# A change to a kernel

A Trainium2 kernel in raw Bass. Each change is traced through the code before it is run; then its result is given, and at the end why.

## The inputs

From the reference program:

~~~python
kernel_name = 'mk_cond_resid_d4_seqx_r2_0bb943'
~~~

The reference program's inputs, by name, type and shape:

~~~text
x: float32 [8, 512, 512]
fside_BxSxS_0: float32 [8, 512, 512]
itok_B_18_1004: int32 [8]
itok_B_0_5: int32 [8]
itok_B_0_8: int32 [8]
itok_B_0_3: int32 [8]
L0_cond_Wq: float32 [512, 512]
L0_cond_bq: float32 [512]
L0_cond_Wk: float32 [512, 512]
L0_cond_bk: float32 [512]
L0_cond_Wv: float32 [512, 512]
L0_cond_bv: float32 [512]
L0_cond_Wo: float32 [512, 512]
L0_cond_bo: float32 [512]
L0_cond_b_prev: float32 [1, 1, 512]
L0_cond_b_self: float32 [1, 1, 512]
L1_cond_braak_embed: float32 [6, 512]
L2_cond_W1: float32 [10, 512, 128]
L2_cond_b1: float32 [10, 128]
L2_cond_W2: float32 [10, 128, 512]
L2_cond_b2: float32 [10, 512]
L2_cond_gamma: float32 [10, 512]
L2_cond_beta: float32 [10, 512]
L3_cond_lora_A: float32 [4, 16, 512]
L3_cond_lora_B: float32 [4, 512, 16]
L3_cond_lang_embed: float32 [4, 512]
~~~

## The kernel

This version passes the check below. Parts that the changes do not touch are left out, as marked.

~~~python
from contextlib import ExitStack
import concourse.bass as bass
from concourse import mybir
F32 = mybir.dt.float32
F16 = mybir.dt.float16
I32 = mybir.dt.int32
ALU = mybir.AluOpType
ACT = mybir.ActivationFunctionType
AX_X = mybir.AxisListType.X
B, S, D = 8, 512, 512
H, DH = 16, 32
P = 128
NT = S // P
ND = D // P
NG, NJ = H // 4, 4
NSTEP = NG * NT
STAGES, LANGS, A, RLANGS, RANK = 6, 10, 128, 4, 16
SCALE = 1.0 / float(DH) ** 0.5
# ... lines 19 to 25 left out
DMAS_PER_STACK = 3 * NJ * 16
LOW_ROW = 32
LR = 32
NROWS = LOW_ROW + H
def order_mid(tail, head):
    adapters = []
# ... lines 32 to 42 stand in the diff
        return [("PART", n, step) for n in range(PARTS - 1)] + [step]
    slots = [("IN", NT), ("IN", NT + 1), ("PART", 0, ("K", 0)), ("IN", NT + 2), ("PART", 1, ("K", 0)),
             ("IN", NT + 3), ("K", 0)] + parts(("Q", 0)) + parts(("KS", 0))
    for g in range(1, NG):
        slots += parts(("K", g)) + parts(("Q", g)) + parts(("KS", g))
    for kind in ("VS", "V"):
        for n in range(NG):
            slots += parts((kind, n))
# ... lines 51 to 56 stand in the diff
        out += later.get(i, [])
        if maxima and i >= opens[maxima[0][1]]:
            out.append(maxima.pop(0))
        elif not maxima and not rows:
            out.append(("MROW",))
            rows = True
            late = i + PARTS
        if adapters:
            out += [a for a in (adapters.pop(0),) if a]
        if rows and not sums and i >= late and not adapters:
# ... lines 67 to 87 stand in the diff
    def give(bank, step):
        uses[bank].append(step)
    n = m = 0
    for step in order_mid(False, True):
        if step[0] == "IN":
            give((1, 3)[step[1] % 2], step)
        elif step[0] in ("Q", "K", "KS", "VS", "V"):
# ... lines 95 to 99 left out
        elif step[0] in ("MROW", "SROW"):
            give({"MROW": 4, "SROW": 6}[step[0]], step)
    for g in range(NG):
        give(3, ("SELF", g))
# ... lines 104 to 112 left out
    ring = {"X1T": (0, 1), "P1T": (0, 1), "S1": (2, 3), "PV1": (4, 6), "NIN": NIN_BANKS}
    for t in range(NT):
        give((4, 6)[t // 2], ("WO", t))
    for step in ORDER_L1:
        if step[0] in ring:
            give(ring[step[0]][step[1] % len(ring[step[0]])], step)
    for step in order_mid(True, False):
        if step[0] not in ("NORM", "SCALE", "SQ"):
            give(2, step)
    where = {step: (k, c) for k, steps in uses.items() for c, step in enumerate(steps)}
    return where, {k: len(steps) for k, steps in uses.items()}
WHERE, USES = plan_banks()
# ... lines 125 to 132 stand in the diff
               ("X3T", 1), ("SQ", 2), ("ADP", 3), ("LOW", 1), ("SQ", 3)] + norm[2]
            + [("LORA", 0), ("LORA", 1), ("SCALE", 2), ("X3T", 2), ("SCALE", 3), ("LOW", 2), ("X3T", 3),
               ("LORA", 2), ("LOW", 3), ("LORA", 3)])
def plan_last():
    order = [step for step in order_last() if step in WHERE and step[0] != "WO"]
    skip = [step for step in WHERE if step in order or step[0] == "NIN"]
    count = {k: (B - 1) * USES[k] + BEFORE[k] + min([WHERE[step][1] for step in skip if WHERE[step][0] == k]
                                                  + [USES[k]]) for k in USES}
    where = {}
    for step in order:
        k = ADAPTER_BANKS[step[1]] if step in ADAPTER_STEPS else WHERE[step][0]
        where[step] = (k, count[k])
        count[k] += 1
    return where
ADAPTER_STEPS = set(order_mid(True, False))
BEFORE = {k: NIN_BANKS.count(k) + (k == 2) for k in USES}
LAST = plan_last()
def build_program(nc, x, f, len_, stage_, lang_, rlang_, Wq, bq, Wk, bk, Wv, bv, Wo, bo, b_prev, b_self,
                  embed, W1, b1, W2, b2, gamma, beta, lora_A, lora_B, lang_embed, out):
    ctx = ExitStack()
    with ctx:
        def sb(name, shape, dt=F32):
            return ctx.enter_context(nc.sbuf_tensor(name, shape, dt))
        def sem(name):
            return ctx.enter_context(nc.semaphore(name))
# ... lines 158 to 163 stand in the diff
        bias_k = sb("bias_k", [P, NG])
        bias_ks = sb("bias_ks", [P, NG])
        bo_rows = sb("bo_rows", [P, D])
        head_cols = sb("head_cols", [P, NG, H])
        head_rows = sb("head_rows", [NROWS, NG, P], F16)
        tiles_in = sb("tiles_in", [P, NT, D])
        xT = sb("xT", [P, 2, ND, S], F16)
        fT = sb("fT", [P, 2, ND, S], F16)
        f16 = sb("f16", [P, 2, NT, D], F16)
        qk32 = sb("qk32", [P, 3, S])
        half = sb("half", [P, 2, 4, S], F16)
        prod = sb("prod", [P, S])
        KQ = sb("KQ", [P, NJ, NG, 2, S], F16)
        V = sb("V", [P, NT, D])
        vsT = sb("vsT", [P, NG, S])
        nmx = sb("nmx", [P, NT, H])
        esum = sb("esum", [P, NT, H])
        self2 = sb("self2", [H, 2, S])
        norms16 = sb("norms16", [NROWS, 2, S], F16)
        shift = sb("shift", [H, S], F16)
        big = sb("big", [P, 2, NJ, S])
        t1 = sb("t1", [P, S])
        t2 = sb("t2", [P, S])
        x1 = sb("x1", [P, NT, D])
        ecol = sb("ecol", [P, NT + ND * LR])
        q1 = sb("q1", [P, 2, D])
        q1T = sb("q1T", [P, 2, 2, ND, P], F16)
        p1_both = sb("p1_both", [P, 2, 2, S])
        nmax = sb("nmax", [P, 2])
        rsum = sb("rsum", [P, 2])
        rrec = sb("rrec", [P, NT])
# ... lines 195 to 214 left out
        p1T = p1_both[:, 1].bitcast(F16).rearrange("p a (h k n) -> p a h k n", h=2, k=NT)
# ... lines 216 to 223 left out
        mask16 = half[0:B, 0, 0, :]
        mask_dram = nc.dram_tensor("mask_rows", (B, S), F16, kind="Internal").ap()
# ... lines 226 to 230 left out
            if isinstance(b, int) and b == B - 1 and step in LAST:
                return LAST[step]
            k, c = WHERE[step]
            return k, b * USES[k] + (BEFORE[k] + c)
# ... lines 235 to 240 stand in the diff
        def wait_full(eng, step, b):
            k, c = place(step, b)
            eng.wait_ge(full[k], c + 1)
        def wait_read(eng, step, b):
            k, c = place(step, b)
            eng.wait_ge(free[k], c + 1)
        def done(step, b=0):
            return full[place(step, b)[0]]
        def read(step, b=0):
            return free[place(step, b)[0]]
# ... lines 251 to 255 left out
        consts = sem("consts")
# ... lines 257 to 267 left out
        mask_out = sem("mask_out")
        tile_in = [sem(f"tile_in{n}") for n in range(NT)]
        in_hi = sem("in_hi")
        f_hi = sem("f_hi")
        f_lo = sem("f_lo")
        qk_hi = sem("qk_hi")
        qk_lo = sem("qk_lo")
        stacked = [sem(f"stacked{g}") for g in range(NG)]
# ... lines 276 to 296 left out
        q1_done = sem("q1_done")
# ... lines 298 to 301 left out
        rec1 = sem("rec1")
# ... lines 303 to 320 left out
        def hi_lo(eng, out_ap, left, right, first=True, last=True, part=None):
            pairs = [(l[lh], r[rh]) for l, r in zip(left, right) for lh, rh in ((0, 0), (1, 0), (0, 1))]
            each = len(pairs) // PARTS
            at = range(len(pairs)) if part is None else range(part * each, (part + 1) * each)
            for n in at:
                mm = eng.matmul(out_ap, pairs[n][0], pairs[n][1], start=(first and n == 0),
                                stop=(last and n == len(pairs) - 1))
            return mm
        @block.gpsimd
        def _(eng):
            eng.memset(ident[:, :], 0.0).then_inc(consts, 1)
# ... lines 332 to 337 stand in the diff
                for g in range(NG):
                    v = head_rows32[:, g, :].rearrange("h (j d) -> h j d", j=NJ)
                    eng.wait_ge(sel_ready, 1 + NG * n + g)
                    eng.affine_select(out=v, in_=v, compare_op=ALU.not_equal, fill=1.0 / RS, base=-g - low,
                                      pattern=[[-NG, NJ], [0, DH]], channel_multiplier=1).then_inc(sel_ready, 1)
            eng.wait_ge(sel_ready, 1 + 2 * NG)
            eng.iota(kpos, pattern=[[1, S]], base=0, channel_multiplier=0,
                     allow_small_or_imprecise_dtypes=True).then_inc(sel_ready, 1)
            eng.wait_ge(sel_ready, 2 + 2 * NG)
            eng.memset(KQ[MASK_ROW:P, :, :, 1, :], BIG).then_inc(stack_rows, 1)
# ... lines 348 to 367 stand in the diff
                            wait_read(eng, ("ADP", t - 2), i)
                        else:
                            wait_used(eng, NSTEP - 1, i)
                        if t == 0:
                            eng.wait_ge(par_in, i * 96 + 96)
                        wait_read(eng, ("PV1", t), i)
                        eng.tensor_tensor(xb[:, t % 2, :], x1[:, t, :], b2r[:, :], ALU.add).then_inc(xb_done, 1)
                    elif step[0] == "NORM" and step[2] == 0:
                        for t in (step[1], step[1] + 1):
                            wait_full(eng, ("X2T", t), i)
                            eng.wait_ge(xb_done, i * NT + t + 1)
                            eng.tensor_tensor(x1[:, t, :], x1[:, t, :], br[:, :], ALU.add).then_inc(xg_done, 1)
                    elif step[0] == "SCALE":
                        t = step[1]
                        eng.wait_ge(normed, i * NT + t + 1)
                        eng.tensor_tensor(y[:, t % 2, :], y[:, t % 2, :], gr[:, :], ALU.mult).then_inc(scaled, 1)
                        eng.wait_ge(scaled, i * NT + t + 1)
                        eng.wait_ge(xg_done, i * NT + t + 1)
                        eng.tensor_tensor(x1[:, t, :], y[:, t % 2, :], x1[:, t, :], ALU.add).then_inc(x3_done, 1)
            def add_bo(i):
                eng.wait_ge(x_in, i * 16 + 16)
# ... lines 389 to 394 stand in the diff
                mid(True, True, i)
            add_bo(B - 1)
            mid(True, False, B - 1, [step for step in order_last() if step in ADAPTER_STEPS])
        @block.sync
        def _(eng):
# ... lines 400 to 402 left out
            def load_tile(n, b):
                src = x if n < NT else f
                t = n % NT
                if isinstance(b, int):
                    rows = src[b, t * P:(t + 1) * P, :]
                else:
                    rows = src[bass.ds(b, 1), t * P:(t + 1) * P, :].rearrange("a p n -> (a p) n")
                eng.dma_start(tiles_in[:, t, :], rows).then_inc(tile_in[t], 16)
            def whole(src, b):
                if isinstance(b, int):
                    return src[b].rearrange("(t p) n -> p t n", p=P)
                return src[bass.ds(b, 1), :, :].rearrange("a (t p) n -> p (a t) n", p=P)
            def mid(tail, head, i, order=None):
                b = i + 1 if tail else i
                for step in order or order_mid(tail, head):
                    if step[0] == "HALF":
                        g, k = step[2], int(step[1] == "K")
                        if g == 0 and k:
                            row = mask_dram[bass.ds(b, 1), :] if tail else mask_dram[b:b + 1, :]
                            if tail:
# ... lines 423 to 425 left out
                            eng.dma_start(KQ[MASK_ROW:MASK_ROW + 1, :, :, 0, :].rearrange("o j g n -> o (j g) n"),
                                          row.to_broadcast([H, S]).rearrange("(o h) n -> o h n", o=1)
                                          ).then_inc(mask_in, 16)
                        if not k:
                            eng.wait_ge(qk_lo, b * 2 * NG + 2 * g + 2)
                            for r, parts in enumerate((slice(0, 3, 2), slice(1, 3), slice(0, 4, 3))):
                                for j in range(NJ):
                                    eng.dma_start(KQ[r * DH:(r + 1) * DH, j, g, :, :],
                                                  half[j * DH:(j + 1) * DH, g % 2, parts, :]
                                                  ).then_inc(stacked[g], 16)
# ... lines 436 to 439 left out
                    elif step[0] == "LORA":
# ... lines 441 to 446 left out
                        eng.dma_start(dst, x1[:, t, :]).then_inc(stored, 16)
            def params(i):
# ... lines 449 to 452 left out
                eng.dma_start(x1[:, :, :], whole(x, i)).then_inc(x_in, 16)
# ... lines 454 to 464 left out
                for dst, src in ((b2r, b2), (gr, gamma), (br, beta)):
                    eng.dma_start(dst[:, :], src[bass.ds(lang, 1), :].to_broadcast([P, D])).then_inc(par_in, 16)
# ... lines 467 to 470 left out
            def swap_tiles(i):
                for n in range(NT):
                    wait_full(eng, ("NIN", n), i)
                    load_tile(n + NT, i + 1)
            def prefetch(i):
                for t in range(NT):
                    eng.wait_ge(f_lo, i * NT + t + 1)
                    load_tile(t, i + 1)
            load_weight(0)
            for n, v in enumerate((bq, bk, bv, b_self, b_prev)):
                flat = v if len(v.shape) == 1 else v.rearrange("a c n -> (a c n)")
# ... lines 482 to 488 left out
            eng.dma_start(bo_rows[:, :], bo.rearrange("(a n) -> a n", a=1).to_broadcast([P, D])).then_inc(bo_in, 16)
            swap_tiles(-1)
            eng.wait_ge(mask_made, 1)
            eng.dma_start(mask_dram, mask16).then_inc(mask_out, 16)
# ... lines 493 to 496 left out
            eng.wait_ge(mask_out, 16)
# ... lines 498 to 510 left out
        def _(eng):
            def weight_high(n):
                eng.wait_ge(w_in[n % 2], 16 * (n // 2 + 1))
                eng.activation(w_hi[:, W_ORDER[n], :, :], stage32[n % 2], ACT.Copy, scale=WS).then_inc(w_hi_done, 1)
            def take_high(step, b, big_t):
                n = step[1] % NT
                wait_full(eng, step, b)
                eng.activation(big_t[:, 0, :, n * P:(n + 1) * P], bank(step)[:, :].rearrange("p (t n) -> p t n", t=ND),
                               ACT.Copy).then_inc(in_hi, 1)
            def mid(tail, head, i, order=None):
                b = i + 1 if tail else i
                for step in order or order_mid(tail, head):
# ... lines 523 to 530 stand in the diff
                        if k and g >= 1:
                            eng.wait_ge(qk_lo, b * 2 * NG + 2 * g - 1)
                        elif k and tail:
                            eng.wait_ge(qk_lo, b * 2 * NG - 1)
                        elif not k and g >= 2:
                            eng.wait_ge(qk_lo, b * 2 * NG + 2 * g - 2)
                            wait_read(eng, ("KS", g - 2), b)
                        elif not k and tail:
                            eng.wait_ge(qk_lo, i * 2 * NG + 2 * NG - 2 + 2 * g)
                            wait_read(eng, ("KS", NG - 2 + g), i)
                        eng.activation(qk32[:, 2 if k else g % 2, :], bank(step, i)[:, :], ACT.Identity,
                                       bias=(bias_k if k else bias_q)[:, g:g + 1],
                                       scale=1.0 / WS if k else SCALE / WS).then_inc(read(step, i), 1)
                    elif kind == "VS":
                        wait_full(eng, step, b)
                        eng.activation(vsT[:, step[1], :], bank(step, i)[:, :], ACT.Copy, scale=1.0 / WS
                                       ).then_inc(read(step, i), 1)
                    elif kind == "V":
                        wait_full(eng, step, b)
                        eng.activation(V[:, step[1], :], bank(step, i)[:, :], ACT.Copy, scale=1.0 / WS
                                       ).then_inc(read(step, i), 1)
                    elif kind == "SMAX":
# ... lines 553 to 559 left out
                        ins.then_inc(read(step, i), 1)
                    elif kind == "NEG":
                        wait_full(eng, ("SELF", NG - 1), b)
                        if tail:
                            eng.wait_ge(norms_done, b)
                        for t in range(NT):
                            op = eng.activation(self2[:, 0, t * P:(t + 1) * P], lone[3][t * DH:t * DH + H, 0:P],
                                                ACT.Copy, scale=-1.0)
                        op.then_inc(read(("SELF", 0)), NG)
# ... lines 569 to 571 left out
                    elif kind == "X2T":
                        t = step[1]
                        wait_full(eng, step, i)
                        eng.activation(x2T[:, t % 2, :], bank(step, i)[:, :], ACT.Copy).then_inc(read(step, i), 1)
                    elif kind == "HID":
# ... lines 577 to 580 left out
                        eng.activation(hT[:, t % 2, :], bank(step, i)[:, 0:P], ACT.Relu, bias=b1c[:, :]
                                       ).then_inc(read(step, i), 1)
                    elif kind == "SQ":
# ... lines 584 to 587 left out
                    elif kind == "X3T":
                        t = step[1]
                        wait_full(eng, step, i)
                        eng.activation(x3T[:, t % 2, :], bank(step, i)[:, :], ACT.Copy).then_inc(read(step, i), 1)
                    elif kind == "LOW":
                        t = step[1]
                        wait_full(eng, step, i)
                        eng.activation(lowT[:, t % 2, :], bank(step, i)[:, 0:P], ACT.Identity,
                                       bias=ident[:, RANK:RANK + 1]
                                       ).then_inc(read(step, i), 1)
            def attention(i):
                wait_free(eng, ("NORMS", 0), i)
                for n in range(NSTEP):
# ... lines 601 to 603 left out
                    for u in range(2):
                        step = ("ST", g, k, u)
                        wait_full(eng, step, i)
                        eng.activation(big[:, n % 2, 2 * u:2 * u + 2, :], bank(step)[:, :, :], ACT.Exp
                                       ).then_inc(read(step), 1)
                wait_full(eng, ("PREPB",), i)
                eng.activation(lowB[:, :], lone[2][:, :], ACT.Copy).then_inc(read(("PREPB",)), 1)
                wait_full(eng, ("PREPA",), i)
                eng.activation(ecol[:, :], lone[3][:, 0:NT + ND * LR], ACT.Copy).then_inc(read(("PREPA",)), 1)
            def layer1(i, head, order=ORDER_L1):
                for step in order:
                    kind = step[0]
                    t = step[-1]
                    if kind == "NIN" and head:
                        take_high(step, i, xT)
                    elif kind == "X1T":
                        wait_full(eng, step, i)
                        eng.activation(q1T[:, t % 2, 0, :, :], bank(step, i)[:, :].rearrange("p (t n) -> p t n", t=ND),
                                       ACT.Copy).then_inc(q1_hi, 1)
                    elif kind == "WO":
# ... lines 624 to 627 left out
                        eng.activation(q1[:, t % 2, :], x1[:, t, :], ACT.Identity, bias=ecol[:, t:t + 1]
                                       ).then_inc(q1_done, 1)
                    elif kind == "S1":
                        eng.wait_ge(max1, i * NT + t + 1)
                        if t >= 2:
                            wait_full(eng, ("P1T", t - 2), i)
                        eng.activation(p1[:, t % 2, :], bank(step, i)[:, :], ACT.Exp, bias=nmax[:, t % 2:t % 2 + 1],
                                       accum_out=rsum[:, t % 2:t % 2 + 1]).then_inc(read(step, i), 1)
                    elif kind == "P1T":
                        wait_full(eng, step, i)
                        if t >= 2:
                            wait_full(eng, ("PV1", t - 2), i)
                        eng.activation(p1T[:, t % 2, 0, :, :], bank(step, i)[:, :].rearrange("p (t n) -> p t n", t=NT),
                                       ACT.Copy, scale=PS).then_inc(p1_hi, 1)
            weight_high(0)
            for n in range(NT):
                take_high(("NIN", n), -1, xT)
# ... lines 645 to 659 left out
        def _(eng):
# ... lines 661 to 663 left out
            eng.wait_ge(consts, 3)
# ... lines 665 to 675 left out
            eng.tensor_scalar(mask16, kpos, lens_f[:, 0:1], -BIG, ALU.is_ge, ALU.mult).then_inc(mask_made, 1)
            def weight_low(n):
                eng.wait_ge(w_hi_done, n + 1)
                eng.scalar_tensor_tensor(out=w_lo[:, W_ORDER[n], :, :], in0=stage32[n % 2], scalar=WS,
                                         in1=w_hi[:, W_ORDER[n], :, :], op0=ALU.mult, op1=ALU.subtract
# ... lines 681 to 684 left out
            def biases():
# ... lines 686 to 688 left out
                eng.tensor_tensor(bias_k[:, :], of_k[:, 1, :], cols[:, 4:8], ALU.add).then_inc(bias_done, 1)
                eng.tensor_tensor(t2[:, 0:4], pair[6][:, 1, 0:NG], cols[:, 0:4], ALU.add).then_inc(sums_done, 1)
                eng.tensor_tensor(t2[:, 4:8], of_k[:, 0, :], cols[:, 4:8], ALU.add).then_inc(sums_done, 1)
                eng.wait_ge(sums_done, 2)
                eng.tensor_scalar(bias_q[:, :], t2[:, 0:4], SCALE, None, ALU.mult).then_inc(bias_done, 1)
                eng.tensor_scalar(bias_ks[:, :], t2[:, 4:8], WS, None, ALU.mult).then_inc(bias_done, 1)
            def take_low(step, b, big_t, high_count):
                n = step[1] % NT
                at = slice(n * P, (n + 1) * P)
# ... lines 698 to 703 stand in the diff
                base = i * (NT // 2 * NEWTON) + t // 2 * NEWTON
                each = NEWTON // (NORM_PIECES - 1)
                for n in range(piece * each, min(piece * each + each, NEWTON)):
                    if n == 0:
# ... lines 708 to 710 left out
                    if n == 0:
                        op = eng.tensor_scalar(var, st[:, :, 2], 1.0 / D, EPS, ALU.mult, ALU.add)
                    elif n == 1:
                        op = eng.tensor_scalar(c_int, si[:, :, 3], 1, None, ALU.logical_shift_right)
                    elif n == 2:
                        op = eng.tensor_scalar(r_int, c_int, -1, 0x5F3759DF, ALU.mult, ALU.add)
                    elif n % 4 == 3:
                        op = eng.tensor_tensor(c, r, r, ALU.mult)
                    elif n % 4 == 0:
                        op = eng.tensor_tensor(c, c, var, ALU.mult)
                    elif n % 4 == 1:
                        op = eng.tensor_scalar(c, c, -0.5, 1.5, ALU.mult, ALU.add)
                    else:
                        op = eng.tensor_tensor(r, r, c, ALU.mult)
                    op.then_inc(newton, 1)
                if piece == NORM_PIECES - 1:
                    eng.wait_ge(newton, base + NEWTON)
                    for n in range(2):
                        eng.tensor_scalar(y[:, n, :], y[:, n, :], st[:, n, 1:2], st[:, n, 4:5], ALU.add, ALU.mult
                                          ).then_inc(normed, 1)
            def mid(tail, head, i, order=None):
                b = i + 1 if tail else i
                for step in order or order_mid(tail, head):
# ... lines 734 to 748 stand in the diff
                        if g >= 1:
                            wait_full(eng, ("SELF", g - 1), b)
                        elif tail:
                            wait_full(eng, ("SELF", NG - 1), i)
                        eng.scalar_tensor_tensor(out=prod[:, :], in0=bank(step, i)[:, :], scalar=bias_ks[:, g:g + 1],
                                                 in1=qk32[:, g % 2, :], op0=ALU.add, op1=ALU.mult
                                                 ).then_inc(read(step, i), 1)
# ... lines 756 to 763 left out
                    elif kind == "MROW":
                        wait_full(eng, step, b)
                        wait_read(eng, ("SELF", NG - 1), b)
                        if tail:
# ... lines 768 to 771 left out
                        eng.tensor_tensor(self2[:, 1, :], shift[:, :], bank(step, i)[0:H, 0, :], ALU.subtract
                                          ).then_inc(read(step, i), 1)
                        eng.tensor_tensor(self2[:, 0, :], shift[:, :], self2[:, 0, :], ALU.subtract
                                          ).then_inc(self_diff, 2)
                    elif kind == "SROW":
                        wait_full(eng, step, b)
                        eng.wait_ge(self_exp, b + 1)
                        eng.tensor_tensor(norms[:, 0, :], bank(step, i)[0:H, 0, :], self2[:, 1, :], ALU.mult
                                          ).then_inc(read(step, i), 1)
                        wait_read(eng, step, b)
                        eng.tensor_tensor(norms[:, 0, :], norms[:, 0, :], self2[:, 0, :], ALU.add).then_inc(den, 1)
                        eng.wait_ge(den, b * 2 + 1)
                        eng.reciprocal(norms[:, 0, :], norms[:, 0, :]).then_inc(den, 1)
                        if tail:
                            eng.wait_ge(stored, b * NT * 16)
                        eng.wait_ge(den, b * 2 + 2)
                        eng.tensor_tensor(norms[:, 1, :], norms[:, 0, :], self2[:, 0, :], ALU.mult
                                          ).then_inc(norms_done, 1)
                        eng.wait_ge(norms_done, b + 1)
                        eng.tensor_scalar(norms16[0:H, :, :], norms[:, :, :], RS, None, ALU.mult).then_inc(norms_hi, 1)
                        eng.wait_ge(norms_hi, b + 1)
                        eng.scalar_tensor_tensor(out=norms16[LOW_ROW:NROWS, :, :], in0=norms[:, :, :], scalar=RS,
                                                 in1=norms16[0:H, :, :], op0=ALU.mult, op1=ALU.subtract
                                                 ).then_inc(norms_lo, 1)
                    elif kind == "ADP":
# ... lines 797 to 801 left out
                        eng.scalar_tensor_tensor(out=y[:, t % 2, :], in0=bank(step, i)[:, :], scalar=1.0,
                                                 in1=xb[:, t % 2, :], op0=ALU.mult, op1=ALU.add,
                                                 accum_out=st[:, t % 2, 0:1]).then_inc(read(step, i), 1)
                        wait_read(eng, step, i)
                        eng.tensor_scalar(st[:, t % 2, 1:2], st[:, t % 2, 0:1], -1.0 / D, None, ALU.mult
# ... lines 807 to 809 left out
                    elif kind == "LORA":
                        t = step[1]
                        wait_full(eng, step, i)
                        eng.tensor_tensor(x1[:, t, :], bank(step, i)[:, :], x1[:, t, :], ALU.add
                                          ).then_inc(read(step, i), 1)
            def take_norms(g, i):
                wait_full(eng, ("NORMS", g), i)
                eng.tensor_copy(spread[:, g, :], lone[2][:, :]).then_inc(read(("NORMS", g)), 1)
                wait_full(eng, ("SELFW", g), i)
                wait_read(eng, ("VS", g), i)
                eng.tensor_tensor(vsT[:, g, :], lone[3][:, :], vsT[:, g, :], ALU.mult
                                  ).then_inc(read(("SELFW", g)), 1)
            def finish_group(g, i):
                wait_full(eng, ("PV", g), i)
                wait_read(eng, ("NORMS", g), i)
                eng.tensor_tensor(t1[:, :], bank(("PV", g))[:, :], spread[:, g, :], ALU.mult
                                  ).then_inc(read(("PV", g)), 1)
                wait_read(eng, ("PV", g), i)
                wait_read(eng, ("SELFW", g), i)
                eng.tensor_tensor(t2[:, :], t1[:, :], vsT[:, g, :], ALU.add).then_inc(att_f32, 1)
                eng.wait_ge(att_f32, i * NG + g + 1)
                eng.tensor_scalar(aT[:, 0, g, :], t2[:, :], cols[:, 8 + g:9 + g], None, ALU.add).then_inc(att_hi, 1)
                eng.wait_ge(att_hi, i * NG + g + 1)
                eng.scalar_tensor_tensor(out=aT[:, 1, g, :], in0=t2[:, :], scalar=cols[:, 8 + g:9 + g],
                                         in1=aT[:, 0, g, :], op0=ALU.add, op1=ALU.subtract).then_inc(att_lo, 1)
            def attention(i):
                eng.wait_ge(prep_in, i * 48 + 48)
# ... lines 837 to 848 stand in the diff
                    if kind == "NIN" and head:
                        take_low(step, i, xT, i * 2 * NT + (2 * NT + t + 1))
                    elif kind == "WO":
                        eng.wait_ge(x_bo, i * NT + t + 1)
                        wait_full(eng, step, i)
                        eng.scalar_tensor_tensor(out=x1[:, t, :], in0=bank(step, i)[:, t % 2, :], scalar=1.0 / WS,
                                                 in1=x1[:, t, :], op0=ALU.mult, op1=ALU.add
                                                 ).then_inc(read(step, i), 1)
                    elif kind == "X1T":
                        eng.wait_ge(q1_hi, i * NT + t + 1)
                        eng.tensor_tensor(q1T[:, t % 2, 1, :, :], bank(step, i)[:, :].rearrange("p (t n) -> p t n", t=ND),
                                          q1T[:, t % 2, 0, :, :], ALU.subtract).then_inc(read(step, i), 1)
                    elif kind == "S1":
                        wait_full(eng, step, i)
                        if t >= 2:
                            wait_read(eng, ("S1", t - 2), i)
                        eng.tensor_reduce(nmax[:, t % 2:t % 2 + 1], bank(step, i)[:, :], AX_X, ALU.max,
                                          negate=True).then_inc(max1, 1)
                    elif kind == "P1T":
                        wait_read(eng, ("S1", t), i)
                        eng.tensor_scalar(rrec[:, t:t + 1], rsum[:, t % 2:t % 2 + 1], PS, None, ALU.mult
                                          ).then_inc(sum1, 1)
                        eng.wait_ge(sum1, i * NT + t + 1)
                        eng.reciprocal(rrec[:, t:t + 1], rrec[:, t:t + 1]).then_inc(rec1, 1)
                        eng.wait_ge(p1_hi, i * NT + t + 1)
                        eng.scalar_tensor_tensor(out=p1T[:, t % 2, 1, :, :],
                                                 in0=bank(step, i)[:, :].rearrange("p (t n) -> p t n", t=NT), scalar=PS,
# ... lines 876 to 887 stand in the diff
                take_low(("NIN", n), -1, xT, n + 1)
            weight_low(1)
            bias_rows(1)
            biases()
# ... lines 892 to 894 left out
            eng.wait_ge(mask_out, 16)
# ... lines 896 to 907 left out
        def _(eng):
# ... lines 909 to 924 left out
            def weights(w, d, n):
                at = slice(n * P, (n + 1) * P)
                return w_hi[:, w, d, at], w_lo[:, w, d, at]
            def transpose4(step, src, b):
# ... lines 929 to 934 stand in the diff
                    if step == ("VS", 0) and isinstance(b, int):
                        eng.wait_ge(w_lo_done, 4)
                    if step == ("Q", 0):
                        wait_read(eng, ("IN", 2 * NT - 2), b)
                        wait_read(eng, ("IN", 2 * NT - 1), b)
# ... lines 940 to 944 left out
                else:
                    src = xT if kind == "K" else fT
                    left = [weights({"Q": 0, "K": 1, "KS": 1, "VS": 2}[kind], d, g) for d in range(ND)]
                    right = [(src[:, 0, d, :], src[:, 1, d, :]) for d in range(ND)]
                return hi_lo(eng, bank(step)[:, :], left, right, part=part)
            def mid(tail, head, i, order=None):
                b = i + 1 if tail else i
                for step in order or order_mid(tail, head):
                    kind = step[0]
                    if kind == "IN":
# ... lines 955 to 957 left out
                        transpose4(step, tiles_in[:, n, :], i)
                    elif kind == "PART":
                        project(step[2], step[1], b)
                    elif kind in ("Q", "K", "KS", "VS", "V"):
                        project(step, PARTS - 1, b).then_inc(done(step, i), 1)
                    elif kind == "SELF":
                        g = step[1]
                        if g == 0 and not tail:
# ... lines 966 to 968 left out
                        wait_read(eng, ("KS", g), b)
# ... lines 970 to 973 left out
                        mm.then_inc(done(step, i), 1)
                    elif kind == "SMAX":
                        _, g, u = step
                        t, q = divmod(u, 2)
                        if u == 0:
                            eng.wait_ge(stacked[g], b * DMAS_PER_STACK + DMAS_PER_STACK)
# ... lines 980 to 985 left out
                        mm.then_inc(done(step, i), 1)
                    elif kind == "MROW":
# ... lines 988 to 991 left out
                        mm.then_inc(done(step, i), 1)
                    elif kind == "SROW":
# ... lines 994 to 998 left out
                        mm.then_inc(done(step, i), 1)
                    elif kind == "X2T":
                        t = step[1]
                        wait_read(eng, ("PV1", t), i)
                        wait_free(eng, step, i)
                        transpose4(step, x1[:, t, :], i)
                    elif kind == "HID":
# ... lines 1006 to 1010 left out
                            mm = eng.matmul(bank(step, i)[:, 0:P], w1[:, d, :], x2T[:, t % 2, d * P:(d + 1) * P],
                                            start=(d == 0), stop=(d == ND - 1))
                        mm.then_inc(done(step, i), 1)
                    elif kind == "ADP":
# ... lines 1015 to 1020 stand in the diff
                        wait_free(eng, step, i)
                        transpose4(step, x1[:, t, :], i)
                    elif kind == "LOW":
                        t = step[1]
# ... lines 1025 to 1030 left out
                        mm.then_inc(done(step, i), 1)
                    elif kind == "LORA":
# ... lines 1033 to 1035 left out
                        eng.matmul(bank(step, i)[:, :], lowT[:, step[1] % 2, :], lowB[:, :], start=True, stop=True
                                   ).then_inc(done(step, i), 1)
            def scores(n, i):
                g, k = divmod(n, NT)
                for u in range(2):
# ... lines 1041 to 1045 left out
                    mm.then_inc(done(step), 1)
            def values(n, i):
# ... lines 1048 to 1058 left out
                mm.then_inc(pv_done if k < NT - 1 else done(("PV", g)), 1)
            def spread_norms(g, i):
                if g == 0:
                    eng.wait_ge(norms_lo, i + 1)
                for n, name in enumerate(("NORMS", "SELFW")):
                    wait_free(eng, (name, g), i)
                    eng.matmul(lone[2 + n][:, :], head_rows[:, g, :], norms16[:, n, :], start=True, stop=True
                               ).then_inc(done((name, g)), 1)
            def small_tables(i):
# ... lines 1068 to 1073 left out
                mm.then_inc(done(("PREPB",)), 1)
# ... lines 1075 to 1078 left out
                mm.then_inc(done(("PREPA",)), 1)
# ... lines 1080 to 1092 left out
            def next_x(step, i):
# ... lines 1094 to 1096 left out
                transpose4(step, tiles_in[:, n, :], i)
            def layer1(i, head, order=ORDER_L1):
                for step in order:
                    kind, t = step[0], step[-1]
                    if kind == "NIN" and head:
                        next_x(step, i)
                    elif kind == "WOP":
# ... lines 1104 to 1107 left out
                        hi_lo(eng, bank(("WO", t))[:, t % 2, :],
                              [(aT[:, 0, g, at], aT[:, 1, g, at]) for g in range(NG - 1)],
                              [(w_hi[:, 3, g, :], w_lo[:, 3, g, :]) for g in range(NG - 1)], last=False)
                    elif kind == "WO":
# ... lines 1112 to 1114 left out
                        hi_lo(eng, bank(step, i)[:, t % 2, :], [(aT[:, 0, g, at], aT[:, 1, g, at])],
                              [(w_hi[:, 3, g, :], w_lo[:, 3, g, :])], first=False).then_inc(done(step, i), 1)
                    elif kind == "X1T":
                        eng.wait_ge(q1_done, i * NT + t + 1)
                        wait_free(eng, step, i)
                        transpose4(step, q1[:, t % 2, :], i)
                    elif kind == "S1":
                        wait_read(eng, ("X1T", t), i)
                        wait_free(eng, step, i)
                        hi_lo(eng, bank(step, i)[:, :],
                              [(q1T[:, t % 2, 0, d, :], q1T[:, t % 2, 1, d, :]) for d in range(ND)],
                              [(fT[:, 0, d, :], fT[:, 1, d, :]) for d in range(ND)]).then_inc(done(step, i), 1)
                    elif kind == "P1T":
                        wait_read(eng, ("S1", t), i)
# ... lines 1129 to 1141 stand in the diff
                next_x(("NIN", n), -1)
            vector_rows(1)
            vector_cols(0)
            vector_cols(1)
            eng.wait_ge(w_lo_done, 2)
# ... lines 1147 to 1162 left out
_OUTS = [((B, S, D), 'float32')]
def kernel(**inputs):
# ... lines 1165 to 1170 left out
    for name in _INS:
        a = _np.ascontiguousarray(inputs[name])
        arrays[f"in_{name}_dram"] = a
        args.append(nc.dram_tensor(f"in_{name}_dram", a.shape, _mybir.dt.from_np(a.dtype), kind="ExternalInput").ap())
    for n, (shape, dtype) in enumerate(_OUTS):
        dt = _mybir.dt.from_np(_np.dtype(dtype))
        args.append(nc.dram_tensor(f"out_{n}_dram", shape, dt, kind="ExternalOutput").ap())
# ... lines 1178 to 1181 left out
~~~

## The check

Each version is built for the chip and then run in the instruction-level simulator with its race detector on. The run must end, and the outputs must be finite and agree with the reference within bounds. A version can fail by a data race, a semaphore race, a deadlock, NaN or inf, wrong values, a read of memory that it has not written, or a refusal by the build. The simulator fills memory that was never written with NaN and refuses most reads of bytes that still belong to an earlier tile.

## Change 1, to the kernel above

~~~diff
--- before.py
+++ after.py
@@ -32,11 +32,11 @@
     if tail:
         n0, n2 = ([("NORM", t, n) for n in range(NORM_PIECES)] for t in (0, 2))
         adapters = [("X2T", 0), None, ("HID", 0), None, ("ADP", 0), None, ("X2T", 1), ("SQ", 0), ("HID", 1), ("ADP", 1),
-                    ("SQ", 1), n0[0], ("X2T", 2), n0[1], ("HID", 2), n0[2], ("X2T", 3), n0[3], ("HID", 3), n0[4],
-                    n0[5], None, ("SCALE", 0), None, ("SCALE", 1), ("X3T", 0), None, ("LOW", 0), None, ("ADP", 2),
-                    None, ("ADP", 3), ("SQ", 2), ("LORA", 0), ("SQ", 3), ("X3T", 1), n2[0], ("LOW", 1), n2[1],
-                    n2[2], ("LORA", 1), n2[3], n2[4], n2[5], ("SCALE", 2), None, ("SCALE", 3), ("X3T", 2), None,
-                    ("LOW", 2), None, ("LORA", 2), ("X3T", 3), None, ("LOW", 3), None, ("LORA", 3)]
+                    None, ("SQ", 1)] + n0 + [None, ("SCALE", 0), None, ("SCALE", 1), ("X3T", 0), ("PV1", 2), None,
+                    ("LOW", 0), ("X2T", 2), None, ("PV1", 3), ("LORA", 0), ("HID", 2), None, ("X3T", 1), ("ADP", 2),
+                    ("X2T", 3), None, ("LOW", 1), ("HID", 3), ("SQ", 2), ("LORA", 1), ("ADP", 3), None, ("SQ", 3)] + n2 + [
+                    ("SCALE", 2), None, ("SCALE", 3), ("X3T", 2), None, ("LOW", 2), None, ("LORA", 2), ("X3T", 3),
+                    None, ("LOW", 3), None, ("LORA", 3)]
     if not head:
         return [step for step in adapters if step]
     def parts(step):
@@ -51,6 +51,9 @@
     opens = [slots.index(("Q", g)) + OPEN[g] for g in range(NG)]
     maxima = [("SMAX", g, u) for g in range(NG) for u in range(2 * NT)]
     out, later = [], {}
+    f16_at = slots.index(("KS", NG - 1)) + F16_AFTER
+    for n in range(NT):
+        later[f16_at + 2 * n] = [("F16", n)]
     rows = sums = False
     for i, step in enumerate(slots):
         out.append(step)
@@ -67,21 +70,22 @@
             out.append(("SROW",))
             sums = True
         if step[0] in ("K", "Q"):
-            later[i + 1] = [("HALF",) + step]
+            later.setdefault(i + 1, []).append(("HALF",) + step)
         if step[0] == "KS":
-            later[i + 2 * PARTS] = [("SELF", step[1])]
+            later.setdefault(i + 2 * PARTS, []).append(("SELF", step[1]))
         if step == ("VS", 2):
-            later[i + PARTS - 1] = [("NEG",)]
+            later.setdefault(i + PARTS - 1, []).append(("NEG",))
     assert rows and i >= max(later)
     return out + [a for a in adapters if a] + ([] if sums else [("SROW",)])
+F16_AFTER = 6
 OPEN = (16, 13, 13, 15)
 PARTS = 3
 NEWTON = 15
 NORM_PIECES = 6
 ORDER_L1 = [("WOP", 1), ("WOP", 2), ("WO", 0), ("WOP", 3), ("WO", 1), ("X1T", 0), ("WO", 2), ("WO", 3),
             ("X1T", 1), ("S1", 0), ("X1T", 2), ("S1", 1), ("X1T", 3), ("P1T", 0), ("S1", 2),
-            ("P1T", 1), ("PV1", 0), ("S1", 3), ("P1T", 2), ("PV1", 1), ("NIN", 0), ("P1T", 3), ("NIN", 1),
-            ("PV1", 2), ("NIN", 2), ("NIN", 3), ("PV1", 3)]
+            ("P1T", 1), ("PV1", 0), ("S1", 3), ("P1T", 2), ("NIN", 0), ("NIN", 1), ("PV1", 1), ("P1T", 3),
+            ("NIN", 2), ("NIN", 3)]
 NIN_BANKS = (3, 0, 3, 1)
 def plan_banks():
     uses = {k: [] for k in (0, 1, 2, 3, 4, 6)}
@@ -125,8 +129,7 @@
 ADAPTER_BANKS = (2, 3, 0, 1)
 def order_last():
     norm = {t: [("NORM", t, n) for n in range(NORM_PIECES)] for t in (0, 2)}
-    cut = ORDER_L1.index(("PV1", 1)) + 1
-    return ([step for step in ORDER_L1[:cut]]
+    return (ORDER_L1[:-3]
             + [("X2T", 0), ("P1T", 3), ("HID", 0), ("X2T", 1), ("PV1", 2), ("ADP", 0), ("HID", 1), ("SQ", 0),
                ("PV1", 3), ("ADP", 1), ("SQ", 1), ("X2T", 2)] + norm[0]
             + [("HID", 2), ("X2T", 3), ("SCALE", 0), ("HID", 3), ("X3T", 0), ("SCALE", 1), ("ADP", 2), ("LOW", 0),
@@ -158,6 +161,7 @@
         ident = sb("ident", [P, P])
         w_hi = sb("w_hi", [P, 4, ND, D], F16)
         w_lo = sb("w_lo", [P, 4, ND, D], F16)
+        ones = sb("ones", [P, 1])
         vecs = sb("vecs", [20, P])
         cols = sb("cols", [P, 20])
         bias_q = sb("bias_q", [P, NG])
@@ -235,6 +239,9 @@
         def bank(step, b=0):
             k = place(step, b)[0]
             return lone[k] if k < 4 else pair[k]
+        def tile_of(step, b):
+            view = bank(step, b)
+            return view[:, 0, :] if len(view.shape) == 3 else view[:, :]
         def wait_free(eng, step, b):
             k, c = place(step, b)
             eng.wait_ge(free[k], c)
@@ -332,6 +339,8 @@
             eng.memset(head_cols[:, :, :], 0.0).then_inc(consts, 1)
             eng.memset(head_rows32[:, :, :], 0.0).then_inc(consts, 1)
             eng.wait_ge(consts, 3)
+            eng.memset(ones[:, :], 1.0).then_inc(consts, 1)
+            eng.wait_ge(consts, 4)
             eng.affine_select(out=ident[:, :], in_=ident[:, :], compare_op=ALU.not_equal, fill=1.0,
                               base=0, pattern=[[-1, P]], channel_multiplier=1).then_inc(sel_ready, 1)
             for n, low in enumerate((0, LOW_ROW)):
@@ -348,20 +357,29 @@
             eng.wait_ge(stack_rows, 1)
             eng.memset(KQ[MASK_ROW:P, :, :, 0, :], 1.0).then_inc(stack_rows, 1)
             eng.wait_ge(stack_rows, 2)
+            def split(high, low, src, high_done, count, low_done):
+                eng.tensor_tensor(high, src, ones[:, 0:1].to_broadcast([P, S]), ALU.mult).then_inc(high_done, 1)
+                eng.wait_ge(high_done, count)
+                eng.tensor_tensor(low, src, high, ALU.subtract).then_inc(low_done, 1)
             def mid(tail, head, i, order=None):
                 b = i + 1 if tail else i
                 for step in order or order_mid(tail, head):
-                    if step[0] == "IN":
-                        n = step[1] - NT
-                        eng.wait_ge(f_hi, b * NT + n + 1)
-                        eng.tensor_tensor(f16[:, 1, n, :], tiles_in[:, n, :], f16[:, 0, n, :], ALU.subtract
-                                          ).then_inc(f_lo, 1)
+                    if step[0] == "F16":
+                        n = step[1]
+                        wait_full(eng, ("IN", NT + n), b)
+                        if tail:
+                            wait_full(eng, ("PV1", NT - 1), i)
+                        split(f16[:, 0, n, :], f16[:, 1, n, :], tiles_in[:, n, :], f_hi, b * NT + n + 1, f_lo)
                     elif step[0] == "HALF":
                         g, k = step[2], int(step[1] == "K")
-                        eng.wait_ge(qk_hi, b * 2 * NG + 2 * g + 2 - k)
+                        wait_read(eng, step[1:], b)
+                        if g >= 2:
+                            eng.wait_ge(stacked[g - 2], b * DMAS_PER_STACK + DMAS_PER_STACK)
+                        elif tail:
+                            eng.wait_ge(stacked[NG - 2 + g], i * DMAS_PER_STACK + DMAS_PER_STACK)
                         hi = 0 if k else 2
-                        eng.tensor_tensor(half[:, g % 2, hi + 1, :], qk32[:, 2 if k else g % 2, :],
-                                          half[:, g % 2, hi, :], ALU.subtract).then_inc(qk_lo, 1)
+                        split(half[:, g % 2, hi, :], half[:, g % 2, hi + 1, :], qk32[:, 2 if k else g % 2, :],
+                              qk_hi, b * 2 * NG + 2 * g + 2 - k, qk_lo)
                     elif step[0] == "X2T":
                         t = step[1]
                         if t >= 2:
@@ -389,6 +407,7 @@
                 for t in range(NT):
                     eng.tensor_tensor(x1[:, t, :], x1[:, t, :], bo_rows[:, :], ALU.add).then_inc(x_bo, 1)
             eng.wait_ge(bo_in, 16)
+            eng.wait_ge(mask_out, 16)
             mid(False, True, 0)
             with eng.Fori(0, B - 1) as i:
                 add_bo(i)
@@ -523,8 +542,6 @@
                     kind = step[0]
                     if kind == "IN":
                         take_high(step, b, fT)
-                        n = step[1] - NT
-                        eng.activation(f16[:, 0, n, :], tiles_in[:, n, :], ACT.Copy).then_inc(f_hi, 1)
                     elif kind in ("Q", "K"):
                         g, k = step[1], int(kind == "K")
                         wait_full(eng, step, b)
@@ -698,6 +715,13 @@
                 eng.wait_ge(in_hi, high_count)
                 eng.tensor_tensor(big_t[:, 1, :, at], bank(step)[:, :].rearrange("p (t n) -> p t n", t=ND),
                                   big_t[:, 0, :, at], ALU.subtract).then_inc(read(step), 1)
+            def add_values(step, i):
+                t = step[1]
+                eng.wait_ge(rec1, i * NT + t + 1)
+                wait_full(eng, step, i)
+                eng.wait_ge(q1_done, i * NT + t + 1)
+                eng.scalar_tensor_tensor(out=x1[:, t, :], in0=tile_of(step, i), scalar=rrec[:, t:t + 1],
+                                         in1=x1[:, t, :], op0=ALU.mult, op1=ALU.add).then_inc(read(step, i), 1)
             def norm_piece(t, piece, i):
                 si = st[:, :, :].bitcast(I32)
                 var, r, c, c_int, r_int = st[:, :, 3], st[:, :, 4], st[:, :, 5], si[:, :, 5], si[:, :, 4]
@@ -734,15 +758,8 @@
                     kind = step[0]
                     if kind == "IN":
                         take_low(step, b, fT, b * 2 * NT + step[1] + 1)
-                    elif kind == "HALF":
-                        g, k = step[2], int(step[1] == "K")
-                        wait_read(eng, step[1:], b)
-                        if g >= 2:
-                            eng.wait_ge(stacked[g - 2], b * DMAS_PER_STACK + DMAS_PER_STACK)
-                        elif tail:
-                            eng.wait_ge(stacked[NG - 2 + g], i * DMAS_PER_STACK + DMAS_PER_STACK)
-                        eng.tensor_copy(half[:, g % 2, 0 if k else 2, :], qk32[:, 2 if k else g % 2, :]
-                                        ).then_inc(qk_hi, 1)
+                    elif kind == "PV1":
+                        add_values(step, i)
                     elif kind == "KS":
                         g = step[1]
                         wait_full(eng, step, b)
@@ -837,12 +854,11 @@
                 for c in range(ND):
                     eng.tensor_copy(smallb4[:, :, c, 0:RANK], smallb[:, :, :]).then_inc(copied, 1)
                 take_norms(0, i)
-                for g in range(NG):
-                    if g < 2:
-                        take_norms(2 * g + 1, i)
+                finish_group(0, i)
+                for g in range(1, NG):
+                    take_norms(g, i)
+                for g in range(1, NG):
                     finish_group(g, i)
-                    if g < 1:
-                        take_norms(2, i)
             def layer1(i, head, order=ORDER_L1):
                 for step in order:
                     kind, t = step[0], step[-1]
@@ -876,12 +892,7 @@
                                                  in1=p1T[:, t % 2, 0, :, :], op0=ALU.mult, op1=ALU.subtract
                                                  ).then_inc(read(step, i), 1)
                     elif kind == "PV1":
-                        eng.wait_ge(rec1, i * NT + t + 1)
-                        wait_full(eng, step, i)
-                        eng.wait_ge(q1_done, i * NT + t + 1)
-                        eng.scalar_tensor_tensor(out=x1[:, t, :], in0=bank(step, i)[:, 0, :],
-                                                 scalar=rrec[:, t:t + 1], in1=x1[:, t, :],
-                                                 op0=ALU.mult, op1=ALU.add).then_inc(read(step, i), 1)
+                        add_values(step, i)
             weight_low(0)
             bias_rows(0)
             for n in range(NT):
@@ -929,6 +940,14 @@
                 for d in range(4):
                     mm = eng.transpose(bank(step, b)[:, d * P:(d + 1) * P], src[:, d * P:(d + 1) * P], ident[:, :])
                 mm.then_inc(done(step, b), 1)
+            def weigh_values(step, i):
+                t = step[1]
+                if t == 0:
+                    eng.wait_ge(f_lo, i * NT + NT)
+                wait_read(eng, ("P1T", t), i)
+                wait_free(eng, step, i)
+                hi_lo(eng, tile_of(step, i), [(p1T[:, t % 2, 0, k, :], p1T[:, t % 2, 1, k, :]) for k in range(NT)],
+                      [(f16[:, 0, k, :], f16[:, 1, k, :]) for k in range(NT)]).then_inc(done(step, i), 1)
             def project(step, part, b):
                 kind, g = step
                 if part == 0:
@@ -1015,6 +1034,8 @@
                         wait_free(eng, step, i)
                         eng.matmul(bank(step, i)[:, :], hT[:, step[1] % 2, :], w2[:, :], start=True, stop=True
                                    ).then_inc(done(step, i), 1)
+                    elif kind == "PV1":
+                        weigh_values(step, i)
                     elif kind == "X3T":
                         t = step[1]
                         eng.wait_ge(x3_done, i * NT + t + 1)
@@ -1129,13 +1150,7 @@
                         wait_free(eng, step, i)
                         transpose4(step, p1[:, t % 2, :], i)
                     elif kind == "PV1":
-                        if t == 0:
-                            eng.wait_ge(f_lo, i * NT + NT)
-                        wait_read(eng, ("P1T", t), i)
-                        wait_free(eng, step, i)
-                        hi_lo(eng, bank(step, i)[:, 0, :],
-                              [(p1T[:, t % 2, 0, k, :], p1T[:, t % 2, 1, k, :]) for k in range(NT)],
-                              [(f16[:, 0, k, :], f16[:, 1, k, :]) for k in range(NT)]).then_inc(done(step, i), 1)
+                        weigh_values(step, i)
             eng.wait_ge(free[2], 1)
             vector_rows(0)
             for n in range(NT):
~~~

### Trace

1. Inventory, in diff order.
- `order_mid`: the adapters list is re-ordered and now holds `("PV1", 2)` and `("PV1", 3)`. `F16` steps enter through `later`, and the `HALF`/`SELF`/`NEG` entries use `setdefault`.
- `ORDER_L1`: `("NIN", 0)` and `("NIN", 1)` now stand before `("PV1", 1)`, and PV1 2 and 3 are gone.
- `order_last`: the cut by index becomes `ORDER_L1[:-3]`.
- New `ones` [128,1] fp32, memset on GpSimd, `consts` 3 to 4.
- New `tile_of`, which gives a 2-D view of a lone or pair bank.
- GpSimd `split`: high and low halves of `f16` and `half`, raising `f_hi`, `f_lo`, `qk_hi`, `qk_lo`. GpSimd also waits on `mask_out`.
- ScalarE no longer writes `f16` high. VectorE no longer writes the `half` high parts.
- VectorE `add_values` and TensorE `weigh_values` are factored out and called from `mid` and `layer1`.
- VectorE attention: `take_norms` and `finish_group` are re-ordered.

2. Does the slot schedule still hold its assert? Slots are 7 + 6 + 27 + 24 = 64, indices 0 to 63, with `("KS",3)` at index 39. F16 lands at 45, 47, 49, 51. SELF 3 lands at 45 and joins the same list through `setdefault`. VS 2 is at 48, so NEG lands at 50. `i >= max(later)` is 63 >= 51. The adapters list has 62 entries, so it runs out at index 61 and SROW can still be placed. The build-time assertion passes.

3. Who writes `ones` before `split` reads it? `eng.memset(ones[:, :], 1.0)` is followed by `eng.wait_ge(consts, 4)` on the same engine, ahead of every `mid`. VectorE's `eng.wait_ge(consts, 3)` is met by the first three memsets only, because the fourth is issued after GpSimd's own wait for 3. The product runs on SBUF operands (`tiles_in`, `qk32`, `f16`, `half`), so GpSimd touches no PSUM here.

4. Is the high half complete before the low half reads it? `split` waits `high_done >= count`. For HALF the count is b*8 + 2g + 2 - k, so K 0 gives 1 and Q 0 gives 2, matching the slot order K then Q. For F16 the count is b*4 + n + 1. The slot reuse waits on `stacked` moved along with the writer. `qk32` is guarded by `wait_read(eng, step[1:], b)`, which follows ScalarE's increment of `read(step, i)`.

5. Can the F16 rewrite overtake PV1 2 and 3, which now run inside the tail? F16 begins after slot 45 and waits `wait_full(eng, ("PV1", NT - 1), i)`. PV1 3 is adapter entry 28, so TensorE issues it well before. TensorE matmuls complete in program order according to the Trainium skill on TensorE, so PV1 3 full covers PV1 2. No cycle appears: PV1 3 needs P1T 3, which stays in `ORDER_L1`.

6. Do the steady-state bank counts follow the move? The ring now counts only PV1 0 and 1, both found in `ORDER_L1`: bank 4 and bank 6. PV1 2 and 3 are given to bank 2 by `for step in order_mid(True, False)`, in the order in which `mid` issues them. `tile_of` returns `view[:, :]` for a lone bank and `view[:, 0, :]` for a pair bank. The loop body is consistent.

7. What does the last batch's plan hold? `ORDER_L1` now ends `("P1T", 2), ("NIN", 0), ("NIN", 1), ("PV1", 1), ("P1T", 3), ("NIN", 2), ("NIN", 3)`. `ORDER_L1[:-3]` drops P1T 3, NIN 2 and NIN 3. It keeps NIN 0 and NIN 1. Before the change the cut ended at PV1 1, with every NIN after it, so `order_last` held no NIN.

8. Does `plan_last` drop them? Its filter is `if step in WHERE and step[0] != "WO"`. NIN is in `WHERE`, since `ring` has `"NIN": NIN_BANKS`. So NIN 0 and NIN 1 get places, and `count[k] += 1` runs for banks 3 and 0. `skip` affects only the starting count, whose minimum for bank 3 is already at S1 1.
Let the starting count of bank 3 be c3.
- S1 1: c3
- S1 3: c3 + 1
- NIN 0: c3 + 2
- X2T 1 (`ADAPTER_BANKS[1]` = 3): c3 + 3
Bank 0 likewise has one place for NIN 1, ahead of PV1 2 and X2T 2.

9. Does anything execute NIN 0 for batch B-1 = 7? In `layer1` all three engines test `kind == "NIN" and head`. The final `layer1` call is in left-out lines. With `head` false, nothing raises `full[3]` or `free[3]` for that place. With `head` true it would transpose a tile of batch 8, and `load_tile(..., i + 1)` would have to index x[8] of a tensor with B = 8. GpSimd's tail is visible as `mid(True, False, B - 1, ...)`, the headless form, so a skipped NIN is the consistent reading.

10. Follow it. TensorE reaches X2T 1 in batch 7 and executes `wait_free(eng, step, i)`, that is `free[3] >= c3 + 3`. The reads of bank 3 that happened are those up to c3, plus S1 1 and S1 3, giving c3 + 2. The missing increment belongs to NIN 0's `take_low`, which is not issued. Could a later bank-3 use supply it? HID 1 and ADP 1 are behind X2T 1 on TensorE and are themselves filled by it. ScalarE's wait `full[3] >= c3 + 4` cannot be met either. TensorE stops for good. X2T 0 on bank 2 and P1T 3 on bank 1 pass beforehand, as no NIN was counted there.

11. Remaining places. The attention re-order keeps `take_norms(0)`, then `finish_group(0)`, then norms 1 to 3, then groups 1 to 3. TensorE's matching `spread_norms` calls are in left-out lines, so their order cannot be checked. `add_values` keeps its waits on `rec1`, full and `q1_done`. The aliasing of `p1_both` with other buffers is not printed.

12. Weighing. The new GpSimd splits and the PV1 move close by their waits. The slice `ORDER_L1[:-3]` carries two NIN steps into `plan_last`, which reserves uses of banks 3 and 0 that the headless final batch does not make. The expected outcome is TensorE waiting for ever on `free[3]` at X2T 1 of batch 7. The one reservation is the unprinted final `layer1` call.

Verdict before the run: it deadlocks (chance of passing: 7 in 100).

### Result

The version failed with a data race.

~~~text
RaceCondition: Single-core race (core 0)
READ(qk32) without proper synchronization with prior op WRITE(qk32) which is Activation instruction #14, but this READ is only synchronized with Activation instructions through #13.
Prior Instruction I-907 : ACT Activation wait:S[full1]>=4 out=[dt.float32@qk32_set:[[1536, 128], [1, 512]]] in=[dt.float32@bank1_set:[[512, 128], [1, 512]], dt.float32@bias_q_set:[[4, 128], [1, 1]], 0.002762135864009951, 0] func=ActivationFunctionType.Identity  update:S[free1]++1
Current Instruction I-2050 : DVE TensorScalarPtr wait:S[full0]>=3 out=[dt.float32@prod_set:[[512, 128], [1, 512]]] in=[dt.float32@bank0_set:[[512, 128], [1, 512]], dt.float32@bias_ks_set:[[4, 128], [1, 1]], dt.float32@qk32_set:[[1536, 128], [1, 512]]] op0=AluOpType.add reverse0=False op1=AluOpType.mult reverse1=False apply_transpose=False is_tensor_scalar_addr=False is_scalar_tensor_tensor=True is_tensor_tensor_scan=False negate_second_output=False  update:S[free0]++1
~~~

## Trying a fix

VectorE's I-2050 is the KS 0 product into `prod`. It waits for `full[0] >= 3` and reads `qk32` slot 0, written by ScalarE's I-907, Activation #14, which waits for `full[1] >= 4` and raises `free[1]`. VectorE is synchronized only through #13. Its old `HALF` branch held `wait_read(eng, step[1:], b)` between Q and KS; the change moved that wait to GpSimd, and TensorE's full count for KS does not order ScalarE's write. VectorE needs the Q read count itself, so the wait belongs before the product; waiting for `qk_lo` would demand more than needed. A second fault, from steps 7 to 10: `ORDER_L1[:-3]` gives NIN 0 and NIN 1 places in `LAST` that the final batch likely never uses. These must leave `order_last`.

~~~diff
--- before.py
+++ after.py
@@ -130,5 +130,5 @@
 def order_last():
     norm = {t: [("NORM", t, n) for n in range(NORM_PIECES)] for t in (0, 2)}
-    return (ORDER_L1[:-3]
+    return ([step for step in ORDER_L1[:-3] if step[0] != "NIN"]
             + [("X2T", 0), ("P1T", 3), ("HID", 0), ("X2T", 1), ("PV1", 2), ("ADP", 0), ("HID", 1), ("SQ", 0),
                ("PV1", 3), ("ADP", 1), ("SQ", 1), ("X2T", 2)] + norm[0]
@@ -768,4 +768,5 @@
                         elif tail:
                             wait_full(eng, ("SELF", NG - 1), i)
+                        wait_read(eng, ("Q", g), b)
                         eng.scalar_tensor_tensor(out=prod[:, :], in0=bank(step, i)[:, :], scalar=bias_ks[:, g:g + 1],
                                                  in1=qk32[:, g % 2, :], op0=ALU.add, op1=ALU.mult
~~~

`free[k] >= c + 1` for Q g is raised by the very activation that writes `qk32`, and ScalarE issues it without needing KS g, so the wait adds no cycle. Filtering NIN restores the last batch's counts to the steps that run, for either value of `head`. What remains open is the order of TensorE's unprinted `spread_norms` calls against the new attention order, and buffers that may alias `p1_both` while PV1 2 and 3 run in the tail. Chance of passing: 77 in 100.

The patched version passed the check.

The run confirms both hunks together; neither was tested alone, and the patched version was not run on a chip. The Q wait cures the race and keeps the change, giving up no more than VectorE's freedom to run a KS product before its Q copy. That the final batch skips NIN is a guess at left-out lines. "For either value of `head`" rests on them too: it holds only if the final `layer1` call takes its steps from `order_last`. "These must leave `order_last`" is too strong: a filter beside `step[0] != "WO"` in `plan_last` would also drop their places.

## Why change 1 failed

The deciding rule, that engines are ordered only through semaphores, is in the Trainium skill's architecture overview. In the passing kernel VectorE's own queue order protected the product: its `HALF` branch for Q, with the wait, stood ahead of KS. For the second fault the rule is that a reserved use of a bank has to be made, or every later wait on that bank's count falls short by one.

On a chip the read is equally unordered. Twelve KS matmuls usually give ScalarE time, but if it lags, `prod` takes stale or partial data (not run).

The trace in hindsight. Step 4 went wrong: "`qk32` is guarded by `wait_read(eng, step[1:], b)`". After the change that holds for GpSimd's reader only, and no step listed the waits of VectorE's KS branch once the VectorE `HALF` branch was gone. Asking which later VectorE instructions leaned on the removed `wait_read` would have shown it.

Steps 7 to 10 named a second fault, NIN places reserved in `plan_last`. The patched version filters them out, but no run shows the hang. It would also come only in the last batch, while the missing KS edge is already met at group 0. Step 12's "The new GpSimd splits and the PV1 move close by their waits" was too wide.

To carry over. When work and its waits move from one engine's queue to another, take each removed wait and check every later instruction left on the old engine that reads or writes a buffer which the wait protected. A `full` wait on one bank does not by itself order another engine's copy out of a different bank.
